# A change to a kernel

A Trainium2 kernel in Tile. Each change is traced through the code before it is run; then its result is given, and at the end why.

## The inputs

From the reference program:

~~~python
kernel_name = 'mk_adj_preln_d2_adj_256_8f8e17'
def setup_inputs(seed: int = 0):
    np.random.seed(seed)
    _w = jnp.asarray
    def _rec_inputs():
        import jax
        import jax.numpy as jnp
        _gk = jax.random.key(seed)
        x = -0.0005207 + 1.001 * jax.random.normal(jax.random.fold_in(_gk, 1), (8, 2048, 256), jnp.float32)
        _w = (1.0 + jnp.arange(2048, dtype=jnp.float32)) ** -0.5
        _w = _w / _w.mean()
        _pij = jnp.clip(0.0078125 * _w[:, None] * _w[None, :], 0.0, 1.0)
        _a = jax.random.uniform(jax.random.fold_in(_gk, 2), (2048, 2048)) < _pij
        adj = _a.astype(jnp.int32)
        return x, adj
    x, adj = _rec_inputs()
    def _L0_gnn_setup():
        import jax, jax.numpy as jnp
        import numpy as np
        import math
        CHUNK = 256
        NUM_HEADS = 4
        EPS = 1e-05
        key = jax.random.key(seed)
        ks = jax.random.split(key, 12)
        B, N, F = (4, 2048, 256)
        x = jax.random.normal(ks[0], (B, N, F), dtype=jnp.float32)
        adj_matrix = jax.random.randint(ks[1], (N, N), 0, 2, dtype=jnp.int32)
        s = 1.0 / math.sqrt(F)
        Wq = jax.random.normal(ks[2], (F, F), dtype=jnp.float32) * s
        bq = jnp.zeros((F,), dtype=jnp.float32)
        Wk = jax.random.normal(ks[3], (F, F), dtype=jnp.float32) * s
        bk = jnp.zeros((F,), dtype=jnp.float32)
        Wv = jax.random.normal(ks[4], (F, F), dtype=jnp.float32) * s
        bv = jnp.zeros((F,), dtype=jnp.float32)
        Wo = jax.random.normal(ks[5], (F, F), dtype=jnp.float32) * s
        bo = jnp.zeros((F,), dtype=jnp.float32)
        gamma = jnp.ones((F,), dtype=jnp.float32)
        beta = jnp.zeros((F,), dtype=jnp.float32)
        return {'x': x, 'adj_matrix': adj_matrix, 'Wq': Wq, 'bq': bq, 'Wk': Wk, 'bk': bk, 'Wv': Wv, 'bv': bv, 'Wo': Wo, 'bo': bo, 'gamma': gamma, 'beta': beta}
    _L0_gnn_all = _L0_gnn_setup()
    _L0_gnn_in = {k: v for k, v in _L0_gnn_all.items() if k in ('Wq', 'bq', 'Wk', 'bk', 'Wv', 'bv', 'Wo', 'bo', 'gamma', 'beta', )}
    del _L0_gnn_all
    def _L1_gnn_setup():
        import jax, jax.numpy as jnp
        import numpy as np
        IN_F = 256
        OUT_F = 256
        ALPHA = 0.01
        NEG_INF = -1000000000.0
        key = jax.random.key(seed)
        k_inp, k_adj, k_W, k_a = jax.random.split(key, 4)
        inp = jax.random.normal(k_inp, (8, 2048, IN_F), dtype=jnp.float32)
        adj = jax.random.randint(k_adj, (2048, 2048), 0, 2, dtype=jnp.int32)
        gain = 1.414
        lim_W = gain * np.sqrt(6.0 / (IN_F + OUT_F))
        W = jax.random.uniform(k_W, (IN_F, OUT_F), minval=-lim_W, maxval=lim_W, dtype=jnp.float32)
        lim_a = gain * np.sqrt(6.0 / (2 * OUT_F + 1))
        a = jax.random.uniform(k_a, (2 * OUT_F, 1), minval=-lim_a, maxval=lim_a, dtype=jnp.float32)
        return {'inp': inp, 'adj': adj, 'W': W, 'a': a}
    _L1_gnn_all = _L1_gnn_setup()
    _L1_gnn_in = {k: v for k, v in _L1_gnn_all.items() if k in ('W', 'a', )}
    del _L1_gnn_all
    return {
        "x": x,
        "adj": adj,
        "L0_gnn_Wq": _L0_gnn_in["Wq"],
        "L0_gnn_bq": _L0_gnn_in["bq"],
        "L0_gnn_Wk": _L0_gnn_in["Wk"],
        "L0_gnn_bk": _L0_gnn_in["bk"],
        "L0_gnn_Wv": _L0_gnn_in["Wv"],
        "L0_gnn_bv": _L0_gnn_in["bv"],
        "L0_gnn_Wo": _L0_gnn_in["Wo"],
        "L0_gnn_bo": _L0_gnn_in["bo"],
        "L0_gnn_gamma": _L0_gnn_in["gamma"],
        "L0_gnn_beta": _L0_gnn_in["beta"],
        "L1_gnn_W": _L1_gnn_in["W"],
        "L1_gnn_a": _L1_gnn_in["a"],
    }
~~~

## The kernel

This version passes the check below.

~~~python
from contextlib import ExitStack
import concourse.bass as bass
import concourse.tile as tile
from concourse import mybir
from concourse.masks import make_identity
from concourse._compat import with_exitstack
F32 = mybir.dt.float32
BF16 = mybir.dt.bfloat16
I32 = mybir.dt.int32
I8 = mybir.dt.int8
AF = mybir.ActivationFunctionType
ALU = mybir.AluOpType
AX = mybir.AxisListType
PSUM = bass.MemoryType.PSUM
P = 128
EPS = 1e-5
HEADS = 4
CHUNK = 256
CLIP = 10.0
SLOPE = 0.01
SHIFT = 30.0
@with_exitstack
def gnn_two_layers(
    ctx: ExitStack,
    tc: tile.TileContext,
    x: bass.AP,
    adj: bass.AP,
    wq: bass.AP,
    bq: bass.AP,
    wk: bass.AP,
    bk: bass.AP,
    wv: bass.AP,
    bv: bass.AP,
    wo: bass.AP,
    bo: bass.AP,
    gamma: bass.AP,
    beta: bass.AP,
    w1: bass.AP,
    a1: bass.AP,
    out: bass.AP,
):
    nc = tc.nc
    B, N, F = x.shape
    FC = F // P
    DH = F // HEADS
    NP = HEADS // 2
    NT = N // P
    NB = 512
    TB = NB // P
    NNB = N // NB
    NCH = N // CHUNK
    KT = CHUNK // P
    SC = float(DH) ** 0.5
    assert F == 256 and DH == 64 and N % NB == 0 and KT == 2
    const = ctx.enter_context(tc.tile_pool(name="const", bufs=1))
    xpool = ctx.enter_context(tc.tile_pool(name="xpool", bufs=2))
    small = ctx.enter_context(tc.tile_pool(name="small", bufs=4))
    ps = ctx.enter_context(tc.tile_pool(name="ps", bufs=2, space=PSUM))
    def ps_s():
        return ps.tile([P, 2, 512], F32, tag="s", name="ps_s")
    def ps_m():
        return ps.tile([P, 512], F32, tag="m", name="ps_m", bufs=4)
    nc.scalar.preload_act_table_set("natural_log_exp_and_others")
    ident = const.tile([P, P], F32, name="ident")
    make_identity(nc, ident)
    ident_b = const.tile([P, P], BF16, name="ident_b")
    nc.vector.tensor_copy(ident_b, ident)
    neghalf = const.tile([P, TB], F32, name="neghalf")
    nc.gpsimd.memset(neghalf, -0.5)
    negshift = const.tile([P, 1], F32, name="negshift")
    nc.gpsimd.memset(negshift, -SHIFT)
    ones = const.tile([P, DH], F32, name="ones")
    nc.gpsimd.memset(ones, 1.0)
    def row_bcast(pool, src, name):
        t = pool.tile([P, F], F32, name=name)
        nc.sync.dma_start(t, bass.AP(tensor=src.tensor, offset=src.offset, ap=[[0, P], [1, F]]))
        return t
    def column(src, name):
        t = const.tile([P, FC], F32, name=name)
        nc.sync.dma_start(t, src.rearrange("(c p) -> p c", p=P))
        return t
    def load_x(b, nb, tag, bufs):
        t = xpool.tile([P, TB, F], F32, tag=tag, name=tag, bufs=bufs)
        nc.sync.dma_start(t, x[b, nb * NB:(nb + 1) * NB, :].rearrange("(t p) f -> p t f", p=P))
        return t
    bq_c = column(bq, "bq_c")
    bk_c = column(bk, "bk_c")
    bv_r = row_bcast(const, bv, "bv_r")
    wqT = const.tile([P, FC, F], F32, name="wqT")
    wkT = const.tile([P, FC, F], F32, name="wkT")
    wvT = const.tile([P, FC, F], F32, name="wvT")
    woT = const.tile([P, FC, F], F32, name="woT")
    w1s = const.tile([P, FC, F + 2], F32, name="w1s")
    bounds = [const.tile([P, NT, NB], I8, name=f"bound{nb}") for nb in range(NNB)]
    lone = const.tile([P, NT], F32, name="lone")
    g = const.tile([P, NT, F + 1], F32, name="g")
    nc.gpsimd.memset(g[:, :, F:F + 1], 1.0)
    with tc.tile_pool(name="setup", bufs=2) as setup:
        for w, wT in ((wq, wqT), (wk, wkT), (wv, wvT), (wo, woT)):
            raw = setup.tile([P, FC, F], F32, tag="raw", name="raw")
            nc.sync.dma_start(raw, w.rearrange("(c p) f -> p c f", p=P))
            pt = ps_m()
            for di in range(FC):
                for do in range(FC):
                    k = di * FC + do
                    nc.tensor.transpose(pt[:, k * P:(k + 1) * P], raw[:, do, di * P:(di + 1) * P], ident)
            nc.vector.tensor_copy(wT.rearrange("p c f -> p (c f)"), pt)
        for t in range(NT):
            rows = setup.tile([P, N], I32, tag="rows", name="rows", bufs=3)
            nc.sync.dma_start(rows, adj[t * P:(t + 1) * P, :])
            z = setup.tile([P, N], BF16, tag="z", name="z")
            nc.vector.tensor_scalar(z, rows, 0.0, None, op0=ALU.is_equal)
            junk = setup.tile([P, N], BF16, tag="junk", name="junk", bufs=1)
            nc.scalar.activation(junk, z, AF.Copy, accum_out=lone[:, t:t + 1])
            dst = bounds[t // TB]
            for half in range(NT // 8):
                pt = ps.tile([P, 8, P], BF16, tag="m", name="ps_z", bufs=4)
                for k in range(8):
                    m = half * 8 + k
                    nc.tensor.transpose(pt[:, k, :], z[:, m * P:(m + 1) * P], ident_b)
                nc.vector.tensor_scalar(
                    dst[:, half * 8:(half + 1) * 8, (t % TB) * P:(t % TB + 1) * P], pt,
                    -2.0 * CLIP * SC, CLIP * SC, op0=ALU.mult, op1=ALU.add,
                )
        nc.vector.tensor_scalar(lone, lone, float(N), None, op0=ALU.is_equal)
        nc.sync.dma_start(w1s[:, :, 0:F], w1.rearrange("(c p) f -> p c f", p=P))
        for i in range(2):
            a_r = row_bcast(setup, a1[i * F:(i + 1) * F, 0], f"a{i}_r")
            for c in range(FC):
                prod = setup.tile([P, F], F32, tag="prod", name="prod")
                nc.vector.scalar_tensor_tensor(
                    prod, w1s[:, c, 0:F], 1.0, a_r, op0=ALU.mult, op1=ALU.mult,
                    accum_out=w1s[:, c, F + i:F + i + 1],
                )
    work = ctx.enter_context(tc.tile_pool(name="work", bufs=2, reuse_waits="tile"))
    bo_r = row_bcast(const, bo, "bo_r")
    gamma_r = row_bcast(const, gamma, "gamma_r")
    beta_r = row_bcast(const, beta, "beta_r")
    def norm_stats(t4, keep=False):
        stats = small.tile([P, TB, 6], F32, tag="stats", name="stats")
        mv = small.tile([P, TB, 2], F32, tag="mv", name="mv")
        for t in range(TB):
            nc.vector.bn_stats(stats[:, t, :], t4[:, t, :])
            nc.vector.bn_aggr(mv[:, t, :], stats[:, t, :])
        ve = small.tile([P, TB], F32, tag="ve", name="ve")
        nc.vector.tensor_scalar_add(ve, mv[:, :, 1], EPS)
        tag, bufs = ("krn", 2 * NNB) if keep else ("rn", 4)
        rn = small.tile([P, 2, TB], F32, tag=tag, name=tag, bufs=bufs)
        nc.gpsimd.tensor_tensor(rn[:, 0, :], ve, neghalf, op=ALU.pow)
        nc.vector.scalar_tensor_tensor(
            rn[:, 1, :], mv[:, :, 0], -1.0, rn[:, 0, :], op0=ALU.mult, op1=ALU.mult
        )
        return mv, rn
    def norm_relu(dst, src, rn, t):
        nc.scalar.activation(dst, src, AF.Relu, bias=rn[:, 1, t:t + 1], scale=rn[:, 0, t:t + 1])
    def normed_transposed(t4, rn, sums=None):
        hT = work.tile([P, FC, NB], F32, tag="hT", name="hT")
        pts = [ps_m() for _ in range(FC)]
        for t in range(TB):
            hn = work.tile([P, F], F32, tag="hn", name="hn", bufs=3)
            norm_relu(hn, t4[:, t, :], rn, t)
            for c in range(FC):
                nc.tensor.transpose(pts[c][:, t * P:(t + 1) * P], hn[:, c * P:(c + 1) * P], ident)
        if sums is None:
            nc.vector.tensor_copy(hT[:, 0, :], pts[0])
            nc.scalar.activation(hT[:, 1, :], pts[1], AF.Copy)
        else:
            for c in range(FC):
                nc.scalar.activation(hT[:, c, :], pts[c], AF.Copy, accum_out=sums[:, c:c + 1])
        return hT
    def project_qkv(hT, nb, q, k, v):
        cols = slice(nb * NB, (nb + 1) * NB)
        for w, b_c, dst in ((wqT, bq_c, q), (wkT, bk_c, k)):
            for do in range(FC):
                pp = ps_m()
                for di in range(FC):
                    nc.tensor.matmul(
                        pp, w[:, di, do * P:(do + 1) * P], hT[:, di, :], start=di == 0, stop=di == FC - 1
                    )
                nc.scalar.activation(dst[do][:, cols], pp, AF.Identity, bias=b_c[:, do:do + 1])
        for t2 in range(TB // 2):
            pp = ps_m()
            for i in range(2):
                t = 2 * t2 + i
                for di in range(FC):
                    nc.tensor.matmul(
                        pp[:, i * F:(i + 1) * F], hT[:, di, t * P:(t + 1) * P], wvT[:, di, :],
                        start=di == 0, stop=di == FC - 1,
                    )
            t0 = nb * TB + 2 * t2
            nc.vector.tensor_tensor(
                v[:, t0:t0 + 2, :], pp.rearrange("p (i f) -> p i f", i=2),
                bv_r[:, None, :].to_broadcast([P, 2, F]), op=ALU.add,
            )
    def logits(q, k, p, nb, mt):
        s = ps_s()
        for i in range(2):
            nc.tensor.matmul(
                s[:, i, :], k[p][i * DH:(i + 1) * DH, mt * P:(mt + 1) * P],
                q[p][i * DH:(i + 1) * DH, nb * NB:(nb + 1) * NB], start=True, stop=True,
            )
        e = work.tile([P, 2, NB], F32, tag="e", name="e", bufs=6)
        nc.vector.scalar_tensor_tensor(
            e, s, -CLIP * SC, bounds[nb][:, mt, :][:, None, :].to_broadcast([P, 2, NB]),
            op0=ALU.max, op1=ALU.min,
        )
        nc.scalar.activation(e, e, AF.Exp, scale=1.0 / SC)
        return e
    def mix(v, es, ctxT, p, j):
        both = work.tile([P, 2, NB], F32, tag="both", name="both")
        nc.gpsimd.tensor_tensor(both, es[0], es[1], op=ALU.add)
        num = ps_m()
        for kt in range(KT):
            for i in range(2):
                h = 2 * p + i
                nc.tensor.matmul(
                    num[i * DH:(i + 1) * DH, :], v[:, j * KT + kt, h * DH:(h + 1) * DH], es[kt][:, i, :],
                    start=kt == 0, stop=kt == KT - 1,
                )
        total = ps_m()
        for i in range(2):
            nc.tensor.matmul(total[i * DH:(i + 1) * DH, :], ones, both[:, i, :], start=True, stop=True)
        rz = work.tile([P, NB], F32, tag="rz", name="rz")
        nc.scalar.activation(rz, total, AF.Ln)
        nc.scalar.activation(rz, rz, AF.Exp, scale=-1.0)
        if j == 0:
            nc.vector.tensor_tensor(ctxT[:, p, :], num, rz, op=ALU.mult)
        else:
            nc.vector.tensor_tensor(rz, num, rz, op=ALU.mult)
            nc.gpsimd.tensor_tensor(ctxT[:, p, :], ctxT[:, p, :], rz, op=ALU.add)
    def finish_layer0(x4, rn0, ctxT):
        o4 = work.tile([P, TB, F], F32, tag="o4", name="o4", bufs=1)
        for t2 in range(TB // 2):
            pp = ps_m()
            for i in range(2):
                t = 2 * t2 + i
                for c in range(FC):
                    nc.tensor.matmul(
                        pp[:, i * F:(i + 1) * F], ctxT[:, c, t * P:(t + 1) * P], woT[:, c, :],
                        start=c == 0, stop=c == FC - 1,
                    )
            nc.vector.tensor_tensor(
                o4[:, 2 * t2:2 * t2 + 2, :], pp.rearrange("p (i f) -> p i f", i=2),
                bo_r[:, None, :].to_broadcast([P, 2, F]), op=ALU.add,
            )
        for t in range(TB):
            hn = work.tile([P, F], F32, tag="hn", name="hn", bufs=3)
            norm_relu(hn, x4[:, t, :], rn0, t)
            nc.gpsimd.tensor_tensor(o4[:, t, :], o4[:, t, :], hn, op=ALU.add)
        mv, rn = norm_stats(o4)
        for t in range(TB):
            o = o4[:, t, :]
            nc.vector.scalar_tensor_tensor(o, o, mv[:, t, 0:1], gamma_r, op0=ALU.subtract, op1=ALU.mult)
            nc.vector.scalar_tensor_tensor(o, o, rn[:, 0, t:t + 1], beta_r, op0=ALU.mult, op1=ALU.add)
        nc.gpsimd.tensor_tensor(x4, x4, o4, op=ALU.add)
    def start_layer1(x4, nb, sd, sums):
        _, rn = norm_stats(x4)
        hT = normed_transposed(x4, rn, sums[:, nb, :])
        for i in range(TB):
            t = nb * TB + i
            pp = ps_m()[:, 0:F + 2]
            for di in range(FC):
                nc.tensor.matmul(
                    pp, hT[:, di, i * P:(i + 1) * P], w1s[:, di, :], start=di == 0, stop=di == FC - 1
                )
            nc.scalar.activation(g[:, t, 0:F], pp[:, 0:F], AF.Copy)
            nc.vector.tensor_copy(sd[:, :, t], pp[:, F:F + 2])
    def layer1(b, xs, sd, sums):
        hsum = small.tile([P, FC], F32, tag="hsum", name="hsum")
        nc.vector.tensor_reduce(hsum, sums.rearrange("p n c -> p c n"), AX.X, ALU.add)
        pm = ps_m()[:, 0:F]
        for c in range(FC):
            nc.tensor.matmul(
                pm, hsum[:, c:c + 1].to_broadcast([P, P]), w1s[:, c, 0:F], start=c == 0, stop=c == FC - 1
            )
        mean = work.tile([P, F], F32, tag="mean", name="mean", bufs=1)
        nc.scalar.activation(mean, pm, AF.Relu, scale=1.0 / N)
        cd = small.tile([P, 2, NT], F32, tag="cd", name="cd", bufs=2)
        nc.scalar.activation(cd[:, 0, :], sd[:, 1, :], AF.Exp)
        nc.scalar.activation(cd[:, 1, :], sd[:, 1, :], AF.Exp, scale=SLOPE, bias=negshift)
        src = work.tile([P, N], F32, tag="src", name="src", bufs=1)
        for c4 in range(NNB):
            pt = ps_m()
            for i in range(TB):
                t = TB * c4 + i
                nc.tensor.transpose(
                    pt[:, i * P:(i + 1) * P], sd[:, 0, t:t + 1].to_broadcast([P, P]), ident
                )
            nc.scalar.activation(
                src[:, c4 * NB:(c4 + 1) * NB], pt, AF.Exp, scale=1.0 - SLOPE, bias=negshift
            )
        for nb in range(NNB):
            if nb % 2 == 0:
                accs = [a[:, i, :] for a in (ps_s(), ps_s()) for i in range(2)]
            else:
                accs = [ps_m() for _ in range(TB)]
            for j2 in range(NT // 2):
                w = work.tile([P, 2, NB], F32, tag="e", name="w", bufs=6)
                for i in range(2):
                    j = 2 * j2 + i
                    nc.vector.tensor_scalar(
                        w[:, i, :], src[:, nb * NB:(nb + 1) * NB], cd[:, 0, j:j + 1], cd[:, 1, j:j + 1],
                        op0=ALU.mult, op1=ALU.max,
                    )
                nc.vector.scalar_tensor_tensor(
                    w, bounds[nb][:, 2 * j2:2 * j2 + 2, :], 0.0, w, op0=ALU.is_gt, op1=ALU.mult
                )
                for i in range(2):
                    j = 2 * j2 + i
                    for t in range(TB):
                        nc.tensor.matmul(
                            accs[t][:, 0:F + 1], w[:, i, t * P:(t + 1) * P], g[:, j, :],
                            start=j == 0, stop=j == NT - 1,
                        )
            x4 = xs[nb]
            for t in range(TB):
                acc = accs[t]
                rz = small.tile([P, 1], F32, tag="rz1", name="rz1")
                nc.vector.tensor_scalar(rz, acc[:, F:F + 1], 1e-37, None, op0=ALU.max)
                nc.vector.reciprocal(rz, rz)
                r = work.tile([P, F], F32, tag="r", name="r", bufs=2)
                nc.scalar.activation(r, acc[:, 0:F], AF.Relu, scale=rz)
                nc.vector.scalar_tensor_tensor(
                    r, mean, lone[:, nb * TB + t:nb * TB + t + 1], r, op0=ALU.mult, op1=ALU.add
                )
                nc.gpsimd.tensor_tensor(x4[:, t, :], x4[:, t, :], r, op=ALU.add)
            nc.sync.dma_start(out[b, nb * NB:(nb + 1) * NB, :].rearrange("(t p) f -> p t f", p=P), x4)
    def project(b):
        q = [work.tile([P, N], F32, tag=f"q{i}", name=f"q{i}", bufs=1) for i in range(NP)]
        k = [work.tile([P, N], F32, tag=f"k{i}", name=f"k{i}", bufs=1) for i in range(NP)]
        v = work.tile([P, NT, F], F32, tag="v", name="v", bufs=1)
        rns = []
        for nb in range(NNB):
            x4 = load_x(b, nb, "xp", 2)
            _, rn = norm_stats(x4, keep=True)
            project_qkv(normed_transposed(x4, rn), nb, q, k, v)
            rns.append(rn)
        return q, k, v, rns
    qkv = project(0)
    for b in range(B):
        q, k, v, rns = qkv
        sd = small.tile([P, 2, NT], F32, tag="sd", name="sd", bufs=2)
        sums = small.tile([P, NNB, FC], F32, tag="sums", name="sums", bufs=2)
        xs = []
        for nb in range(NNB):
            ctxT = work.tile([P, NP, NB], F32, tag="ctx", name="ctxT")
            ahead = None
            for p in range(NP):
                for j in range(NCH):
                    es = [logits(q, k, p, nb, j * KT + kt) for kt in range(KT)]
                    if ahead is not None:
                        mix(v, ahead[2], ctxT, *ahead[:2])
                    ahead = (p, j, es)
            mix(v, ahead[2], ctxT, *ahead[:2])
            xs.append(load_x(b, nb, "x", NNB))
            finish_layer0(xs[nb], rns[nb], ctxT)
            start_layer1(xs[nb], nb, sd, sums)
        if b + 1 < B:
            qkv = project(b + 1)
        layer1(b, xs, sd, sums)
_INS = [
    "x", "adj", "L0_gnn_Wq", "L0_gnn_bq", "L0_gnn_Wk", "L0_gnn_bk", "L0_gnn_Wv", "L0_gnn_bv",
    "L0_gnn_Wo", "L0_gnn_bo", "L0_gnn_gamma", "L0_gnn_beta", "L1_gnn_W", "L1_gnn_a",
]
def kernel(**inputs):
    import numpy as _np
    import concourse.bacc as _bacc
    import concourse.tile as _tile
    from concourse import mybir as _mybir
    from concourse.bass_utils import run_bass_kernel_spmd as _run
    nc = _bacc.Bacc("TRN2", target_bir_lowering=False, num_devices=1)
    arrays, args = {}, []
    for name in _INS:
        a = _np.ascontiguousarray(inputs[name])
        arrays[f"in_{name}_dram"] = a
        args.append(nc.dram_tensor(f"in_{name}_dram", a.shape, _mybir.dt.from_np(a.dtype), kind="ExternalInput").ap())
    shape = tuple(arrays["in_x_dram"].shape)
    args.append(nc.dram_tensor("out_0_dram", shape, F32, kind="ExternalOutput").ap())
    with _tile.TileContext(nc) as tc:
        gnn_two_layers(tc, *args)
    r = _run(nc, [arrays], core_ids=[0])
    return r.results[0]["out_0_dram"]
~~~

## The check

Each version is built for the chip and then run in the instruction-level simulator with its race detector on. The run must end, and the outputs must be finite and agree with the reference within bounds. A version can fail by a data race, a semaphore race, a deadlock, NaN or inf, wrong values, a read of memory that it has not written, or a refusal by the build. The simulator fills memory that was never written with NaN and refuses most reads of bytes that still belong to an earlier tile. Tile gives a tile its slot at its first write; tiles of one tag take their slots in the order in which the code first writes them, while other ready work may be reordered; a deadlock over slots is found when the kernel is built.

## Change 1, to the kernel above

~~~diff
--- before.py
+++ after.py
@@ -136,102 +136,167 @@
     bo_r = row_bcast(const, bo, "bo_r")
     gamma_r = row_bcast(const, gamma, "gamma_r")
     beta_r = row_bcast(const, beta, "beta_r")
-    def norm_stats(t4, keep=False):
-        stats = small.tile([P, TB, 6], F32, tag="stats", name="stats")
-        mv = small.tile([P, TB, 2], F32, tag="mv", name="mv")
-        for t in range(TB):
-            nc.vector.bn_stats(stats[:, t, :], t4[:, t, :])
-            nc.vector.bn_aggr(mv[:, t, :], stats[:, t, :])
+    def norm_stats(t4, mv, tiles):
+        for t in tiles:
+            stats = small.tile([P, 6], F32, tag="stats", name="stats")
+            nc.vector.bn_stats(stats, t4[:, t, :])
+            nc.vector.bn_aggr(mv[:, t, :], stats)
+    def norm_power(mv, rn):
         ve = small.tile([P, TB], F32, tag="ve", name="ve")
         nc.vector.tensor_scalar_add(ve, mv[:, :, 1], EPS)
-        tag, bufs = ("krn", 2 * NNB) if keep else ("rn", 4)
-        rn = small.tile([P, 2, TB], F32, tag=tag, name=tag, bufs=bufs)
         nc.gpsimd.tensor_tensor(rn[:, 0, :], ve, neghalf, op=ALU.pow)
+    def norm_shift(mv, rn):
         nc.vector.scalar_tensor_tensor(
             rn[:, 1, :], mv[:, :, 0], -1.0, rn[:, 0, :], op0=ALU.mult, op1=ALU.mult
         )
+    def norm_tiles(tag, bufs):
+        mv = small.tile([P, TB, 2], F32, tag="mv", name="mv")
+        rn = small.tile([P, 2, TB], F32, tag=tag, name=tag, bufs=bufs)
         return mv, rn
-    def norm_relu(dst, src, rn, t):
-        nc.scalar.activation(dst, src, AF.Relu, bias=rn[:, 1, t:t + 1], scale=rn[:, 0, t:t + 1])
-    def normed_transposed(t4, rn, sums=None):
-        hT = work.tile([P, FC, NB], F32, tag="hT", name="hT")
-        pts = [ps_m() for _ in range(FC)]
+    def normed(t4, rn, t2):
+        hn = work.tile([P, 2, F], F32, tag="hn", name="hn", bufs=3)
+        for i in range(2):
+            t = 2 * t2 + i
+            nc.scalar.activation(
+                hn[:, i, :], t4[:, t, :], AF.Relu, bias=rn[:, 1, t:t + 1], scale=rn[:, 0, t:t + 1]
+            )
+        return hn
+    def transposed(hns, c):
+        pt = ps_m()
         for t in range(TB):
-            hn = work.tile([P, F], F32, tag="hn", name="hn", bufs=3)
-            norm_relu(hn, t4[:, t, :], rn, t)
+            nc.tensor.transpose(pt[:, t * P:(t + 1) * P], hns[t // 2][:, t % 2, c * P:(c + 1) * P], ident)
+        return pt
+    class Projection:
+        def __init__(self, b):
+            self.b = b
+            self.q = self.k = self.v = None
+            self.x, self.mv, self.rn, self.hns, self.hT = {}, {}, {}, {}, {}
+        def load(self, nb):
+            self.x[nb] = load_x(self.b, nb, "xp", 2)
+            self.mv[nb], self.rn[nb] = norm_tiles("krn", 2 * NNB)
+        def stats(self, nb, tiles):
+            norm_stats(self.x[nb], self.mv[nb], tiles)
+            if tiles[-1] == TB - 1:
+                norm_power(self.mv[nb], self.rn[nb])
+        def shift(self, nb):
+            norm_shift(self.mv[nb], self.rn[nb])
+        def norm(self, nb, t2):
+            self.hns.setdefault(nb, []).append(normed(self.x[nb], self.rn[nb], t2))
+        def turn(self, nb, c):
+            if c == 0:
+                self.hT[nb] = work.tile([P, FC, NB], F32, tag="hT", name="hT")
+            pt = transposed(self.hns[nb], c)
+            if c == 0:
+                nc.vector.tensor_copy(self.hT[nb][:, 0, :], pt)
+            else:
+                nc.scalar.activation(self.hT[nb][:, 1, :], pt, AF.Copy)
+        def tiles(self):
+            self.q = [work.tile([P, N], F32, tag=f"q{i}", name=f"q{i}", bufs=1) for i in range(NP)]
+            self.k = [work.tile([P, N], F32, tag=f"k{i}", name=f"k{i}", bufs=1) for i in range(NP)]
+        def qk(self, nb):
+            cols = slice(nb * NB, (nb + 1) * NB)
+            for w, b_c, dst in ((wqT, bq_c, self.q), (wkT, bk_c, self.k)):
+                for do in range(FC):
+                    pp = ps_m()
+                    for di in range(FC):
+                        nc.tensor.matmul(
+                            pp, w[:, di, do * P:(do + 1) * P], self.hT[nb][:, di, :],
+                            start=di == 0, stop=di == FC - 1,
+                        )
+                    nc.scalar.activation(dst[do][:, cols], pp, AF.Identity, bias=b_c[:, do:do + 1])
+        def values(self, nb):
+            if self.v is None:
+                self.v = work.tile([P, NT, F], F32, tag="v", name="v", bufs=1)
+            for t2 in range(TB // 2):
+                pp = ps_m()
+                for i in range(2):
+                    t = 2 * t2 + i
+                    for di in range(FC):
+                        nc.tensor.matmul(
+                            pp[:, i * F:(i + 1) * F], self.hT[nb][:, di, t * P:(t + 1) * P], wvT[:, di, :],
+                            start=di == 0, stop=di == FC - 1,
+                        )
+                t0 = nb * TB + 2 * t2
+                nc.vector.tensor_tensor(
+                    self.v[:, t0:t0 + 2, :], pp.rearrange("p (i f) -> p i f", i=2),
+                    bv_r[:, None, :].to_broadcast([P, 2, F]), op=ALU.add,
+                )
+        def ready(self, nb):
+            self.load(nb)
+            self.stats(nb, range(TB))
+            self.shift(nb)
+            for t2 in range(TB // 2):
+                self.norm(nb, t2)
             for c in range(FC):
-                nc.tensor.transpose(pts[c][:, t * P:(t + 1) * P], hn[:, c * P:(c + 1) * P], ident)
-        if sums is None:
-            nc.vector.tensor_copy(hT[:, 0, :], pts[0])
-            nc.scalar.activation(hT[:, 1, :], pts[1], AF.Copy)
-        else:
-            for c in range(FC):
-                nc.scalar.activation(hT[:, c, :], pts[c], AF.Copy, accum_out=sums[:, c:c + 1])
-        return hT
-    def project_qkv(hT, nb, q, k, v):
-        cols = slice(nb * NB, (nb + 1) * NB)
-        for w, b_c, dst in ((wqT, bq_c, q), (wkT, bk_c, k)):
-            for do in range(FC):
-                pp = ps_m()
-                for di in range(FC):
+                self.turn(nb, c)
+    class Attention:
+        STEPS = [(nb, p, j) for nb in range(NNB) for p in range(NP) for j in range(NCH)]
+        def __init__(self, proj):
+            self.q, self.k, self.v = proj.q, proj.k, proj.v
+            self.es, self.both, self.num, self.rz, self.ctxT = {}, {}, {}, {}, {}
+        def front(self, n):
+            nb, p, j = self.STEPS[n]
+            ss = []
+            for kt in range(KT):
+                mt = j * KT + kt
+                s = ps_s()
+                for i in range(2):
                     nc.tensor.matmul(
-                        pp, w[:, di, do * P:(do + 1) * P], hT[:, di, :], start=di == 0, stop=di == FC - 1
+                        s[:, i, :], self.k[p][i * DH:(i + 1) * DH, mt * P:(mt + 1) * P],
+                        self.q[p][i * DH:(i + 1) * DH, nb * NB:(nb + 1) * NB], start=True, stop=True,
                     )
-                nc.scalar.activation(dst[do][:, cols], pp, AF.Identity, bias=b_c[:, do:do + 1])
-        for t2 in range(TB // 2):
-            pp = ps_m()
+                ss.append(s)
+            es = self.es[n] = []
+            for kt in range(KT):
+                mt = j * KT + kt
+                e = work.tile([P, 2, NB], F32, tag="e", name="e", bufs=6)
+                nc.vector.scalar_tensor_tensor(
+                    e, ss[kt], -CLIP * SC, bounds[nb][:, mt, :][:, None, :].to_broadcast([P, 2, NB]),
+                    op0=ALU.max, op1=ALU.min,
+                )
+                nc.scalar.activation(e, e, AF.Exp, scale=1.0 / SC)
+                es.append(e)
+            both = self.both[n] = work.tile([P, 2, NB], F32, tag="both", name="both")
+            nc.gpsimd.tensor_tensor(both, es[0], es[1], op=ALU.add)
+        def back(self, n):
+            nb, p, j = self.STEPS[n]
+            es, both = self.es.pop(n), self.both.pop(n)
+            num = self.num[n] = ps_m()
+            for kt in range(KT):
+                for i in range(2):
+                    h = 2 * p + i
+                    nc.tensor.matmul(
+                        num[i * DH:(i + 1) * DH, :], self.v[:, j * KT + kt, h * DH:(h + 1) * DH],
+                        es[kt][:, i, :], start=kt == 0, stop=kt == KT - 1,
+                    )
+            total = ps_m()
             for i in range(2):
-                t = 2 * t2 + i
-                for di in range(FC):
-                    nc.tensor.matmul(
-                        pp[:, i * F:(i + 1) * F], hT[:, di, t * P:(t + 1) * P], wvT[:, di, :],
-                        start=di == 0, stop=di == FC - 1,
-                    )
-            t0 = nb * TB + 2 * t2
-            nc.vector.tensor_tensor(
-                v[:, t0:t0 + 2, :], pp.rearrange("p (i f) -> p i f", i=2),
-                bv_r[:, None, :].to_broadcast([P, 2, F]), op=ALU.add,
-            )
-    def logits(q, k, p, nb, mt):
-        s = ps_s()
-        for i in range(2):
-            nc.tensor.matmul(
-                s[:, i, :], k[p][i * DH:(i + 1) * DH, mt * P:(mt + 1) * P],
-                q[p][i * DH:(i + 1) * DH, nb * NB:(nb + 1) * NB], start=True, stop=True,
-            )
-        e = work.tile([P, 2, NB], F32, tag="e", name="e", bufs=6)
-        nc.vector.scalar_tensor_tensor(
-            e, s, -CLIP * SC, bounds[nb][:, mt, :][:, None, :].to_broadcast([P, 2, NB]),
-            op0=ALU.max, op1=ALU.min,
-        )
-        nc.scalar.activation(e, e, AF.Exp, scale=1.0 / SC)
-        return e
-    def mix(v, es, ctxT, p, j):
-        both = work.tile([P, 2, NB], F32, tag="both", name="both")
-        nc.gpsimd.tensor_tensor(both, es[0], es[1], op=ALU.add)
-        num = ps_m()
-        for kt in range(KT):
-            for i in range(2):
-                h = 2 * p + i
-                nc.tensor.matmul(
-                    num[i * DH:(i + 1) * DH, :], v[:, j * KT + kt, h * DH:(h + 1) * DH], es[kt][:, i, :],
-                    start=kt == 0, stop=kt == KT - 1,
-                )
-        total = ps_m()
-        for i in range(2):
-            nc.tensor.matmul(total[i * DH:(i + 1) * DH, :], ones, both[:, i, :], start=True, stop=True)
-        rz = work.tile([P, NB], F32, tag="rz", name="rz")
-        nc.scalar.activation(rz, total, AF.Ln)
-        nc.scalar.activation(rz, rz, AF.Exp, scale=-1.0)
-        if j == 0:
-            nc.vector.tensor_tensor(ctxT[:, p, :], num, rz, op=ALU.mult)
-        else:
-            nc.vector.tensor_tensor(rz, num, rz, op=ALU.mult)
-            nc.gpsimd.tensor_tensor(ctxT[:, p, :], ctxT[:, p, :], rz, op=ALU.add)
-    def finish_layer0(x4, rn0, ctxT):
-        o4 = work.tile([P, TB, F], F32, tag="o4", name="o4", bufs=1)
-        for t2 in range(TB // 2):
-            pp = ps_m()
+                nc.tensor.matmul(total[i * DH:(i + 1) * DH, :], ones, both[:, i, :], start=True, stop=True)
+            rz = self.rz[n] = work.tile([P, NB], F32, tag="rz", name="rz", bufs=3)
+            nc.scalar.activation(rz, total, AF.Ln)
+            nc.scalar.activation(rz, rz, AF.Exp, scale=-1.0)
+        def close(self, n):
+            nb, p, j = self.STEPS[n]
+            num, rz = self.num.pop(n), self.rz.pop(n)
+            if (p, j) == (0, 0):
+                self.ctxT[nb] = work.tile([P, NP, NB], F32, tag="ctx", name="ctxT")
+            dst = self.ctxT[nb][:, p, :]
+            if j == 0:
+                nc.vector.tensor_tensor(dst, num, rz, op=ALU.mult)
+            else:
+                nc.vector.tensor_tensor(rz, num, rz, op=ALU.mult)
+                nc.gpsimd.tensor_tensor(dst, dst, rz, op=ALU.add)
+    class Between:
+        def __init__(self, nb, proj, attention, sd, sums):
+            self.nb, self.proj, self.attention, self.sd, self.sums = nb, proj, attention, sd, sums
+            self.hn0, self.pp, self.hns = {}, {}, []
+        def load(self):
+            self.x4 = load_x(self.proj.b, self.nb, "x", NNB)
+        def residual(self, t2):
+            self.hn0[t2] = normed(self.x4, self.proj.rn[self.nb], t2)
+        def output(self, t2):
+            ctxT = self.attention.ctxT[self.nb]
+            pp = self.pp[t2] = ps_m()
             for i in range(2):
                 t = 2 * t2 + i
                 for c in range(FC):
@@ -239,125 +304,274 @@
                         pp[:, i * F:(i + 1) * F], ctxT[:, c, t * P:(t + 1) * P], woT[:, c, :],
                         start=c == 0, stop=c == FC - 1,
                     )
+        def take(self, t2):
+            if t2 == 0:
+                self.o4 = work.tile([P, TB, F], F32, tag="o4", name="o4", bufs=1)
+                self.mv, self.rn = norm_tiles("rn", 4)
             nc.vector.tensor_tensor(
-                o4[:, 2 * t2:2 * t2 + 2, :], pp.rearrange("p (i f) -> p i f", i=2),
-                bo_r[:, None, :].to_broadcast([P, 2, F]), op=ALU.add,
+                self.o4[:, 2 * t2:2 * t2 + 2, :], self.pp[t2].rearrange("p (i f) -> p i f", i=2),
+                self.hn0[t2], op=ALU.add,
             )
-        for t in range(TB):
-            hn = work.tile([P, F], F32, tag="hn", name="hn", bufs=3)
-            norm_relu(hn, x4[:, t, :], rn0, t)
-            nc.gpsimd.tensor_tensor(o4[:, t, :], o4[:, t, :], hn, op=ALU.add)
-        mv, rn = norm_stats(o4)
-        for t in range(TB):
-            o = o4[:, t, :]
-            nc.vector.scalar_tensor_tensor(o, o, mv[:, t, 0:1], gamma_r, op0=ALU.subtract, op1=ALU.mult)
-            nc.vector.scalar_tensor_tensor(o, o, rn[:, 0, t:t + 1], beta_r, op0=ALU.mult, op1=ALU.add)
-        nc.gpsimd.tensor_tensor(x4, x4, o4, op=ALU.add)
-    def start_layer1(x4, nb, sd, sums):
-        _, rn = norm_stats(x4)
-        hT = normed_transposed(x4, rn, sums[:, nb, :])
-        for i in range(TB):
-            t = nb * TB + i
-            pp = ps_m()[:, 0:F + 2]
+        def bias(self):
+            nc.vector.tensor_tensor(
+                self.o4, self.o4, bo_r[:, None, :].to_broadcast([P, TB, F]), op=ALU.add
+            )
+        def stats(self, tiles):
+            norm_stats(self.o4, self.mv, tiles)
+            if tiles[-1] == TB - 1:
+                norm_power(self.mv, self.rn)
+        def scaled(self, t):
+            o = self.o4[:, t, :]
+            nc.vector.scalar_tensor_tensor(o, o, self.mv[:, t, 0:1], gamma_r, op0=ALU.subtract, op1=ALU.mult)
+            nc.vector.scalar_tensor_tensor(o, o, self.rn[:, 0, t:t + 1], beta_r, op0=ALU.mult, op1=ALU.add)
+        def add(self, t2):
+            two = slice(2 * t2, 2 * t2 + 2)
+            nc.gpsimd.tensor_tensor(self.x4[:, two, :], self.x4[:, two, :], self.o4[:, two, :], op=ALU.add)
+        def stats1(self, tiles):
+            if tiles[0] == 0:
+                self.mv1, self.rn1 = norm_tiles("rn", 4)
+            norm_stats(self.x4, self.mv1, tiles)
+            if tiles[-1] == TB - 1:
+                norm_power(self.mv1, self.rn1)
+        def shift1(self):
+            norm_shift(self.mv1, self.rn1)
+        def norm1(self, t2):
+            self.hns.append(normed(self.x4, self.rn1, t2))
+        def turn1(self, c):
+            self.pt = transposed(self.hns, c)
+        def keep1(self, c):
+            if c == 0:
+                self.hT = work.tile([P, FC, NB], F32, tag="hT", name="hT")
+            nc.scalar.activation(
+                self.hT[:, c, :], self.pt, AF.Copy, accum_out=self.sums[:, self.nb, c:c + 1]
+            )
+        def values(self, t):
+            pp = self.pp[t] = ps_m()
             for di in range(FC):
                 nc.tensor.matmul(
-                    pp, hT[:, di, i * P:(i + 1) * P], w1s[:, di, :], start=di == 0, stop=di == FC - 1
-                )
-            nc.scalar.activation(g[:, t, 0:F], pp[:, 0:F], AF.Copy)
-            nc.vector.tensor_copy(sd[:, :, t], pp[:, F:F + 2])
-    def layer1(b, xs, sd, sums):
-        hsum = small.tile([P, FC], F32, tag="hsum", name="hsum")
-        nc.vector.tensor_reduce(hsum, sums.rearrange("p n c -> p c n"), AX.X, ALU.add)
-        pm = ps_m()[:, 0:F]
-        for c in range(FC):
-            nc.tensor.matmul(
-                pm, hsum[:, c:c + 1].to_broadcast([P, P]), w1s[:, c, 0:F], start=c == 0, stop=c == FC - 1
+                    pp[:, 0:F + 2], self.hT[:, di, t * P:(t + 1) * P], w1s[:, di, :],
+                    start=di == 0, stop=di == FC - 1,
+                )
+        def keep(self, t):
+            pp = self.pp[t]
+            at = self.nb * TB + t
+            nc.scalar.activation(g[:, at, 0:F], pp[:, 0:F], AF.Copy)
+            nc.vector.tensor_copy(self.sd[:, :, at], pp[:, F:F + 2])
+        def beside(self):
+            return {
+                0: [self.load],
+                2: [lambda: self.residual(0), lambda: self.output(0)],
+                3: [lambda: self.take(0), lambda: self.residual(1), lambda: self.output(1)],
+                4: [lambda: self.take(1), self.bias],
+                5: [lambda: self.stats(range(0, 2))],
+                6: [lambda: self.stats(range(2, 4))],
+                7: [lambda: self.scaled(0), lambda: self.scaled(1), lambda: self.add(0)],
+                8: [lambda: self.scaled(2), lambda: self.scaled(3), lambda: self.add(1)],
+                9: [lambda: self.stats1(range(0, 2))],
+                10: [lambda: self.stats1(range(2, 4))],
+                11: [self.shift1, lambda: self.norm1(0), lambda: self.norm1(1)],
+                12: [lambda: self.turn1(0)],
+                13: [lambda: self.keep1(0), lambda: self.turn1(1)],
+                14: [lambda: self.keep1(1), lambda: self.values(0)],
+                15: [lambda: self.keep(0), lambda: self.values(1)],
+                16: [lambda: self.keep(1), lambda: self.values(2)],
+                17: [lambda: self.keep(2), lambda: self.values(3)],
+                18: [lambda: self.keep(3)],
+            }
+    class Layer1:
+        def __init__(self, b, xs, sd, sums):
+            self.b, self.xs, self.sd, self.sums = b, xs, sd, sums
+            self.src = {}
+        def mean(self):
+            hsum = small.tile([P, FC], F32, tag="hsum", name="hsum")
+            nc.vector.tensor_reduce(hsum, self.sums.rearrange("p n c -> p c n"), AX.X, ALU.add)
+            pm = ps_m()[:, 0:F]
+            for c in range(FC):
+                nc.tensor.matmul(
+                    pm, hsum[:, c:c + 1].to_broadcast([P, P]), w1s[:, c, 0:F], start=c == 0, stop=c == FC - 1
+                )
+            self.average = work.tile([P, F], F32, tag="mean", name="mean", bufs=1)
+            nc.scalar.activation(self.average, pm, AF.Relu, scale=1.0 / N)
+        def targets(self):
+            self.cd = small.tile([P, 2, NT], F32, tag="cd", name="cd", bufs=2)
+            nc.scalar.activation(self.cd[:, 0, :], self.sd[:, 1, :], AF.Exp)
+            nc.scalar.activation(self.cd[:, 1, :], self.sd[:, 1, :], AF.Exp, scale=SLOPE, bias=negshift)
+        def sources(self, nb):
+            pt = ps_m() if nb < 2 or nb % 2 else ps_s()[:, 0, :]
+            for i in range(TB):
+                t = TB * nb + i
+                nc.tensor.transpose(
+                    pt[:, i * P:(i + 1) * P], self.sd[:, 0, t:t + 1].to_broadcast([P, P]), ident
+                )
+            self.src[nb] = work.tile([P, NB], F32, tag="src", name="src")
+            nc.scalar.activation(self.src[nb], pt, AF.Exp, scale=1.0 - SLOPE, bias=negshift)
+        def weights(self, nb, j2):
+            w = work.tile([P, 2, NB], F32, tag="e", name="w", bufs=6)
+            for i in range(2):
+                j = 2 * j2 + i
+                nc.vector.tensor_scalar(
+                    w[:, i, :], self.src[nb], self.cd[:, 0, j:j + 1], self.cd[:, 1, j:j + 1],
+                    op0=ALU.mult, op1=ALU.max,
+                )
+            nc.vector.scalar_tensor_tensor(
+                w, bounds[nb][:, 2 * j2:2 * j2 + 2, :], 0.0, w, op0=ALU.is_gt, op1=ALU.mult
             )
-        mean = work.tile([P, F], F32, tag="mean", name="mean", bufs=1)
-        nc.scalar.activation(mean, pm, AF.Relu, scale=1.0 / N)
-        cd = small.tile([P, 2, NT], F32, tag="cd", name="cd", bufs=2)
-        nc.scalar.activation(cd[:, 0, :], sd[:, 1, :], AF.Exp)
-        nc.scalar.activation(cd[:, 1, :], sd[:, 1, :], AF.Exp, scale=SLOPE, bias=negshift)
-        src = work.tile([P, N], F32, tag="src", name="src", bufs=1)
-        for c4 in range(NNB):
-            pt = ps_m()
-            for i in range(TB):
-                t = TB * c4 + i
-                nc.tensor.transpose(
-                    pt[:, i * P:(i + 1) * P], sd[:, 0, t:t + 1].to_broadcast([P, P]), ident
-                )
-            nc.scalar.activation(
-                src[:, c4 * NB:(c4 + 1) * NB], pt, AF.Exp, scale=1.0 - SLOPE, bias=negshift
-            )
-        for nb in range(NNB):
+            return w
+        def accumulators(self, nb):
             if nb % 2 == 0:
-                accs = [a[:, i, :] for a in (ps_s(), ps_s()) for i in range(2)]
-            else:
-                accs = [ps_m() for _ in range(TB)]
-            for j2 in range(NT // 2):
-                w = work.tile([P, 2, NB], F32, tag="e", name="w", bufs=6)
-                for i in range(2):
-                    j = 2 * j2 + i
-                    nc.vector.tensor_scalar(
-                        w[:, i, :], src[:, nb * NB:(nb + 1) * NB], cd[:, 0, j:j + 1], cd[:, 1, j:j + 1],
-                        op0=ALU.mult, op1=ALU.max,
+                return [a[:, i, :] for a in (ps_s(), ps_s()) for i in range(2)]
+            return [ps_m() for _ in range(TB)]
+        def products(self, accs, w, j2):
+            for i in range(2):
+                j = 2 * j2 + i
+                for t in range(TB):
+                    nc.tensor.matmul(
+                        accs[t][:, 0:F + 1], w[:, i, t * P:(t + 1) * P], g[:, j, :],
+                        start=j == 0, stop=j == NT - 1,
                     )
-                nc.vector.scalar_tensor_tensor(
-                    w, bounds[nb][:, 2 * j2:2 * j2 + 2, :], 0.0, w, op0=ALU.is_gt, op1=ALU.mult
-                )
-                for i in range(2):
-                    j = 2 * j2 + i
-                    for t in range(TB):
-                        nc.tensor.matmul(
-                            accs[t][:, 0:F + 1], w[:, i, t * P:(t + 1) * P], g[:, j, :],
-                            start=j == 0, stop=j == NT - 1,
-                        )
-            x4 = xs[nb]
+        def finish(self, nb, accs):
+            x4 = self.xs[nb]
             for t in range(TB):
                 acc = accs[t]
                 rz = small.tile([P, 1], F32, tag="rz1", name="rz1")
                 nc.vector.tensor_scalar(rz, acc[:, F:F + 1], 1e-37, None, op0=ALU.max)
                 nc.vector.reciprocal(rz, rz)
-                r = work.tile([P, F], F32, tag="r", name="r", bufs=2)
+                r = work.tile([P, F], F32, tag="r", name="r")
                 nc.scalar.activation(r, acc[:, 0:F], AF.Relu, scale=rz)
                 nc.vector.scalar_tensor_tensor(
-                    r, mean, lone[:, nb * TB + t:nb * TB + t + 1], r, op0=ALU.mult, op1=ALU.add
+                    r, self.average, lone[:, nb * TB + t:nb * TB + t + 1], r, op0=ALU.mult, op1=ALU.add
                 )
                 nc.gpsimd.tensor_tensor(x4[:, t, :], x4[:, t, :], r, op=ALU.add)
-            nc.sync.dma_start(out[b, nb * NB:(nb + 1) * NB, :].rearrange("(t p) f -> p t f", p=P), x4)
-    def project(b):
-        q = [work.tile([P, N], F32, tag=f"q{i}", name=f"q{i}", bufs=1) for i in range(NP)]
-        k = [work.tile([P, N], F32, tag=f"k{i}", name=f"k{i}", bufs=1) for i in range(NP)]
-        v = work.tile([P, NT, F], F32, tag="v", name="v", bufs=1)
-        rns = []
-        for nb in range(NNB):
-            x4 = load_x(b, nb, "xp", 2)
-            _, rn = norm_stats(x4, keep=True)
-            project_qkv(normed_transposed(x4, rn), nb, q, k, v)
-            rns.append(rn)
-        return q, k, v, rns
-    qkv = project(0)
+            nc.sync.dma_start(out[self.b, nb * NB:(nb + 1) * NB, :].rearrange("(t p) f -> p t f", p=P), x4)
+    E = mybir.EngineType
+    ctx.enter_context(tc.manual_schedule(engines={E.PE, E.DVE, E.Activation, E.Pool}))
+    STEPS = len(Attention.STEPS)
+    PER = STEPS // NNB
+    proj = Projection(0)
+    proj.tiles()
+    for nb in range(NNB):
+        proj.ready(nb)
+        proj.qk(nb)
+        proj.values(nb)
+    att = Attention(proj)
+    att.front(0)
     for b in range(B):
-        q, k, v, rns = qkv
         sd = small.tile([P, 2, NT], F32, tag="sd", name="sd", bufs=2)
         sums = small.tile([P, NNB, FC], F32, tag="sums", name="sums", bufs=2)
-        xs = []
-        for nb in range(NNB):
-            ctxT = work.tile([P, NP, NB], F32, tag="ctx", name="ctxT")
-            ahead = None
-            for p in range(NP):
-                for j in range(NCH):
-                    es = [logits(q, k, p, nb, j * KT + kt) for kt in range(KT)]
-                    if ahead is not None:
-                        mix(v, ahead[2], ctxT, *ahead[:2])
-                    ahead = (p, j, es)
-            mix(v, ahead[2], ctxT, *ahead[:2])
-            xs.append(load_x(b, nb, "x", NNB))
-            finish_layer0(xs[nb], rns[nb], ctxT)
-            start_layer1(xs[nb], nb, sd, sums)
-        if b + 1 < B:
-            qkv = project(b + 1)
-        layer1(b, xs, sd, sums)
+        blocks = [Between(nb, proj, att, sd, sums) for nb in range(NNB)]
+        todo = {}
+        for nb in range(NNB - 1):
+            for at, work_ in blocks[nb].beside().items():
+                todo.setdefault((nb + 1) * PER + at, []).extend(work_)
+        last = blocks[NNB - 1]
+        todo.setdefault(STEPS - 4, []).append(last.load)
+        ahead = Projection(b + 1) if b + 1 < B else None
+        if ahead:
+            for at, work_ in {
+                10: [lambda: ahead.load(0)],
+                6: [lambda: ahead.stats(0, range(0, 2))],
+                5: [lambda: ahead.stats(0, range(2, 4)), lambda: ahead.load(1)],
+                4: [lambda: ahead.shift(0)],
+                2: [lambda: ahead.norm(0, 0), lambda: ahead.norm(0, 1), lambda: ahead.stats(1, range(0, 2))],
+                1: [lambda: ahead.turn(0, 0), lambda: ahead.stats(1, range(2, 4))],
+                0: [lambda: ahead.turn(0, 1)],
+            }.items():
+                todo.setdefault(STEPS - at, []).extend(work_)
+        for n in range(1, STEPS + 1):
+            if n < STEPS:
+                att.front(n)
+            att.back(n - 1)
+            if n >= 2:
+                att.close(n - 2)
+            for do in todo.get(n, ()):
+                do()
+        for n in range(STEPS + 1, STEPS + 3):
+            for do in todo.get(n, ()):
+                do()
+        last.residual(0)
+        last.residual(1)
+        att.close(STEPS - 1)
+        if ahead:
+            ahead.tiles()
+            ahead.qk(0)
+            ahead.shift(1)
+            ahead.norm(1, 0)
+            ahead.norm(1, 1)
+        last.output(0)
+        last.output(1)
+        last.take(0)
+        last.take(1)
+        last.bias()
+        last.stats(range(TB))
+        if ahead:
+            ahead.values(0)
+            ahead.turn(1, 0)
+            ahead.turn(1, 1)
+        for t in range(TB):
+            last.scaled(t)
+            if t % 2:
+                last.add(t // 2)
+        if ahead:
+            ahead.load(2)
+            ahead.qk(1)
+            ahead.stats(2, range(TB))
+            ahead.values(1)
+        last.stats1(range(TB))
+        last.shift1()
+        if ahead:
+            ahead.shift(2)
+            ahead.norm(2, 0)
+            ahead.norm(2, 1)
+            ahead.turn(2, 0)
+            ahead.turn(2, 1)
+            ahead.load(3)
+            ahead.stats(3, range(TB))
+            ahead.qk(2)
+        last.norm1(0)
+        last.norm1(1)
+        if ahead:
+            ahead.values(2)
+        last.turn1(0)
+        last.keep1(0)
+        last.turn1(1)
+        last.keep1(1)
+        if ahead:
+            ahead.shift(3)
+            ahead.norm(3, 0)
+            ahead.norm(3, 1)
+            ahead.turn(3, 0)
+            ahead.turn(3, 1)
+        for t in range(TB):
+            last.values(t)
+            last.keep(t)
+        one = Layer1(b, [blk.x4 for blk in blocks], sd, sums)
+        if ahead:
+            ahead.qk(3)
+        one.targets()
+        one.sources(0)
+        one.sources(1)
+        if ahead:
+            ahead.values(3)
+        one.mean()
+        pieces = [(nb, j2) for nb in range(NNB) for j2 in range(NT // 2)]
+        ws, accs, done = {}, {}, None
+        for i in range(2):
+            ws[i] = one.weights(*pieces[i])
+        for i, (nb, j2) in enumerate(pieces):
+            if i + 2 < len(pieces):
+                ws[i + 2] = one.weights(*pieces[i + 2])
+            if j2 == 0:
+                accs[nb] = one.accumulators(nb)
+            if j2 == 2 and nb + 1 < NNB and nb + 1 not in one.src:
+                one.sources(nb + 1)
+            one.products(accs[nb], ws.pop(i), j2)
+            if j2 == 1 and nb > 0:
+                one.finish(nb - 1, accs.pop(nb - 1))
+            if ahead and i == len(pieces) - 3:
+                proj = ahead
+                att = Attention(proj)
+                att.front(0)
+        one.finish(NNB - 1, accs.pop(NNB - 1))
 _INS = [
     "x", "adj", "L0_gnn_Wq", "L0_gnn_bq", "L0_gnn_Wk", "L0_gnn_bk", "L0_gnn_Wv", "L0_gnn_bv",
     "L0_gnn_Wo", "L0_gnn_bo", "L0_gnn_gamma", "L0_gnn_beta", "L1_gnn_W", "L1_gnn_a",
~~~

### Trace

1. Hunks in order.
   - `norm_stats` is split into `norm_stats`, `norm_power`, `norm_shift` and `norm_tiles`. The `stats` tile shrinks to `[P, 6]`.
   - `normed` writes `hn` as `[P, 2, F]` with bufs 3. `transposed` takes one `m` bank.
   - `Projection` holds xp, krn, hT, q, k and v.
   - `Attention` has `front` (two `s` tiles, two `e`, `both`), `back` (`num` and `total` on `m`, `rz` bufs 3) and `close` (`ctx`).
   - `Between` spreads the layer-0 finish over steps. The residual now comes from `hn0` directly out of PSUM, and `bo_r` is added afterwards.
   - `Layer1` splits `src` into four `[P, NB]` tiles, bufs 2, and fetches weights two ahead.
   - The driver fixes program order on PE, DVE, Activation and Pool through `tc.manual_schedule`, whose body is not printed.

2. Numbers: NCH = 8, NP = 2, so PER = 16, STEPS = 64, NT = 16, TB = 4. With fixed order, the danger is a first write that waits on a release placed later on the same engine. PSUM: `s` is 2 x 2 banks and `m` is 4, so 8 banks in all, as before.

3. Does SBUF still fit? Bytes per partition, each tile rounded to 32 B.
   - Const: 512+256+32+32+256+32+32+1024+8192+2080+32768+64+16448+3072 = 64800.
   - xpool: 16384+8192 = 24576.
   - small: stats 128, mv 128, ve 128, krn 256, rn 128, hsum 128, cd 256, rz1 128, sd 256, sums 64 = 1600.
   - work: hT 8192, hn 6144, e 24576, both 8192, rz 6144, ctx 8192, o4 4096, mean 1024, src 4096, r 2048, q 16384, k 16384, v 16384 = 121856.
   - Total 212832, against about 208 KiB. That leaves next to nothing. The Trainium skill's SBUF page gives about 208 KiB usable after the descriptor scratch. The old version comes to 212064 on the same count. It fits, but any reservation not printed could eat the margin.

4. `e`, `both`, `s` in the attention loop. At trip n, `front(n)` takes two `s`. Those of n-1 were drained by DVE ops earlier in order. `e` live: 2 for n-1 plus 2 for n, of 6. `both(n)` needs `both(n-2)`, last read in `back(n-2)`, already issued. No cycle at n = 1, 32 or 63.

5. `m` in the loop. `back(n-1)` takes num and total while num(n-2) is live: 3 banks. A pending side tile (`output`, `turn1`, `values`) makes 4. `total` frees at `AF.Ln`, and num(n-2) frees at `close(n-2)`, before the side work. Trip 63: num62, total62, `values(1)` and the pt of `ahead.turn(0, 0)` make 4, and that pt is copied at once. Trip 64: num62, num63, total63 and the pp of `values(1)` make 4, then `close(62)` and `keep(1)` free two. Even when total(n) must wait for num(n-1), `close(n-1)` on DVE needs only the rz and num of n-1 and, at a block's first step, a `ctx` slot, all of them earlier.

6. Is `ctxT` complete when `output` reads it? Block 0's last step is 15, closed at n = 17; `output(0)` runs at n = 18. `ctxT[1]` is first written by `close(16)` at n = 18, so two are live, and `output(1)` at 19 ends the first. The third starts at n = 34. For the last block, `att.close(STEPS - 1)` precedes `last.output(0)`.

7. Block overlap: block nb reaches 18 at key (nb+2)*16+2, where block nb+1 has `residual(0)` and `output(0)`. The list is filled in block order, so `keep(3)` comes first. `self.pp` belongs to its own block. Trips 65 and 66 are run for block 2 by the second loop.

8. `hn`, bufs 3, around the tail: A, B = block 2 norm1 (59); C, D = ahead 0 (62); E, F = last residual; G, H = ahead 1. D needs A, read last by `turn1(1)` at 61. F needs C, read last by `turn(0, 1)` at 64. H = `ahead.norm(1, 1)` needs E, whose reader is `last.take(0)`, written later in the text. Is that a cycle? `take(0)` is on DVE and needs `last.output(0)` on PE, which needs ctxT and `m` banks that `qk(0)`'s Activation ops free, all issued before H. DVE's preceding `shift(1)` needs Pool work from trip 63. Nothing `take(0)` needs sits on Activation behind H, so this is a delay only.
   Onwards: norm(2,0) needs F (`take(1)`), norm(2,1) needs G, last norm1 needs H and then ahead (2,0), read by `turn(2, 1)`; all precede. norm(3,1) needs last norm1(0), read by `last.turn1(1)`, earlier.

9. `hT`, bufs 2: block 2 (61), a0 (63), a1 after `values(0)`; block 2's last read is `values(3)` at 65. a2 needs a0: `values(0)` precedes. last needs a1: `ahead.values(1)` precedes. a3 needs a2: `ahead.values(2)` precedes. This order holds.

10. Other tags. xp: load(2) needs norm(0,1), load(3) needs norm(1,1), both earlier. mv by first write: b2, b2', a0, a1, last, a2, last', a3; each fifth finds its predecessor read out (`shift(1)` precedes stats(3)). krn 8 = two batches. o4: block 2's `add(1)` is at 56, the last block's take after 64. rz: two live of three. q and k rewrites follow `front(63)`, v follows `back(63)`; `g` rewrites in batch b+1 follow every `products` of b.

11. `Layer1`. accs[0] holds both `s`, accs[1] all four `m`. `finish(0)` runs at (1,1), then `sources(2)` at (1,2) picks `ps_s()`, free by then. accs[2] takes `s` at (2,0); `finish(1)` at (2,1) frees `m`; `sources(3)` at (2,2) uses `m`. accs[3] takes `m`. First `weights(2, 0)` is at (1,6), after `sources(2)`. src[2] reuses src[0], last read before (1,0). `w` live 3 of 6.

12. `att.front(0)` sits at i = 29, (3,5). `s` was freed by `finish(2)` at (3,1); `e` then holds ws30, ws31 and two new ones. `Attention(proj)` captures `proj.v` after `values` has set it. Next batch's `back(0)` needs `m`, freed by the preceding `finish(3)`.

13. Python names. In the class body, `NNB` is the outer iterable and `NP`, `NCH` are closures of the function, so the comprehension resolves. Lambdas on `ahead` run within the same b. `tiles[-1]` on a range is legal.

14. Operands and values. `take` adds PSUM pp and SBUF `hn0`, one PSUM input as allowed. The skill's PSUM page forbids GpSimd there; every Pool op here is SBUF. In `keep`, Activation and DVE both read one bank, a collision if simultaneous. Both are ordinary Tile accesses to one tensor, which Tile serialises by bank. Algebra: pp + relu + bo equals the old sum; `bias` precedes `stats`. The per-column `sums` accumulators are all written before `mean`.

15. Weighing: no fault follows from the printed lines. The riskiest new access is the `hn` write of `ahead.norm(1, 1)`, closed by `last.take(0)` depending only on earlier Activation work. The tightest count is SBUF with next to nothing to spare. The forecast is a pass, with a build refusal for space or a missed slot cycle as remaining risk.

Verdict before the run: it passes the check (chance of passing: 82 in 100).

### Result

The version passed the check. It also gave the right result on a Trainium2 chip.

## Why change 1 passed

A near version deadlocked:

~~~text
DeadlockException: Deadlock detected!
Tile xp_5970 (needed by I-5971, InstDMACopy from kernel.py::84) is waiting for a slot of tag 'xp' (without tag= or offset=, a tile's tag is its name) of pool 'xpool' (bufs=2); all of that tag's slots are held by xp_5503, xp_5684.
Tile ps_m_3435 (needed by I-3436, InstMatmult from kernel.py::408) is waiting for a slot of tag 'm' of pool 'ps' (bufs=4); all of that tag's slots are held by ps_m_3378, ps_m_3379, ps_m_3380, ps_m_3381.
[cut]
~~~

From that version to this one (the hunks that bear on the fault; 3 others are left out):

~~~diff
--- before.py
+++ after.py
@@ -403,5 +398,5 @@
             nc.scalar.activation(self.cd[:, 1, :], self.sd[:, 1, :], AF.Exp, scale=SLOPE, bias=negshift)
         def sources(self, nb):
-            pt = ps_m()
+            pt = ps_m() if nb < 2 or nb % 2 else ps_s()[:, 0, :]
             for i in range(TB):
                 t = TB * nb + i
~~~

The place most easily broken is the bank that `sources(2)` takes. `accumulators(1)` returns `[ps_m() for _ in range(TB)]`, all four `m` slots, and they stay held until `finish(1)` at piece (2,1). `sources(2)` is issued at (1,2), because `weights(2, 0)` at (1,6) reads `self.src[2]`.

In the near version `pt = ps_m()` asks for a fifth `m` slot there. The message shows this: `ps_m_3435`, wanted by an `InstMatmult` at kernel.py::408, with `ps_m_3378` to `ps_m_3381` as holders. Counted from the hunk header, 408 is the transpose in `sources`. With PE's order kept as written, `products(accs[1], ...)` for the later pieces stand behind that transpose, so the holders can never be finished: a cycle. The wait of `xp_5970` is likely downstream of the stalled engines.

The new `ps_s()[:, 0, :]` for `nb` = 2 uses a tag that `finish(0)` freed at (1,1). Its pair comes back after the `AF.Exp` read, before `accs[2]` needs both slots at (2,0). `sources(3)` may use `ps_m()`, since it comes at (2,2), after `finish(1)`.

The rule, bufs slots per tag with a slot taken at the first write, comes from the check's description and the message. The earlier kernel was protected by filling `src` before its `nb` loop.

The trace in hindsight. Step 11 decided it: it followed `accs[1]` on all four `m`, `sources(2)` on a freed `ps_s()`, and `sources(3)` after `finish(1)`. One false phrase is in step 1: "The residual now comes from `hn0` directly out of PSUM". `hn0` is a `work` tile in SBUF; only `pp` is in PSUM, as step 14 has it. Step 15 named the `hn` write of `ahead.norm(1, 1)` as the riskiest access; the near run points to `sources(2)`, which step 11 had closed. The space sum recounts to 212832, and the build settles the space doubt of step 3. Steps 2 and 8 rest on `tc.manual_schedule`, whose body is left out; the build found no slot cycle. No second fault was named.

To carry over. When a change fixes the engine order and moves a producer inside an accumulation loop, list at its issue point who holds every slot of its PSUM tag, and check that those holders' remaining matmuls do not stand behind it on the same engine.
